# A change to a kernel

A Trainium2 kernel in raw Bass. Each change is traced through the code before it is run; then its result is given, and at the end why.

## The inputs

From the reference program:

~~~python
kernel_name = 'mk_decoder_postln_d2_seqx_r4_f53d2a'
~~~

The reference program's inputs, by name, type and shape:

~~~text
x: float32 [16, 128, 512]
ctx_2048: float32 [16, 128, 512]
pos_BxS2: int32 [16, 128]
itok_BxS_4096_4607: int32 [16, 128]
mask_BxS2_bk0: bool [16, 128]
L0_attn_A_log: float32 [512, 16]
L0_attn_x_proj_w: float32 [32, 512]
L0_attn_x_proj_b: float32 [32]
L0_attn_dt_proj_w: float32 [512, 512]
L0_attn_dt_proj_b: float32 [512]
L0_attn_out_proj_w: float32 [512, 512]
L0_attn_out_proj_b: float32 [512]
L0_xattn_Wq: float32 [2048, 512]
L0_xattn_Wk: float32 [512, 512]
L0_xattn_Wv: float32 [512, 512]
L0_xattn_Wo: float32 [512, 2048]
L0_xattn_q_norm_w: float32 [128]
L0_xattn_k_norm_w: float32 [128]
L0_ffn_W_g: float32 [2048, 512]
L0_ffn_W_u: float32 [2048, 512]
L0_ffn_W_d: float32 [512, 2048]
L1_attn_Wq: float32 [512, 512]
L1_attn_Wk: float32 [128, 512]
L1_attn_Wv: float32 [128, 512]
L1_attn_Wo: float32 [512, 512]
L1_xattn_norm_w: float32 [512]
L1_xattn_wq: float32 [512, 512]
L1_xattn_wk: float32 [512, 512]
L1_xattn_wv: float32 [512, 512]
L1_xattn_wo: float32 [512, 512]
L1_xattn_wg: float32 [512, 512]
L1_ffn_gate_w: float32 [64, 512]
L1_ffn_mask_up_w: float32 [8, 512, 8]
L1_ffn_gate_proj_w: float32 [8, 352, 512]
L1_ffn_up_proj_w: float32 [8, 352, 512]
L1_ffn_down_proj_w: float32 [8, 512, 352]
L1_ffn_inv_map: int32 [8, 8]
~~~

## The kernel

This version passes the check below. Parts that the changes do not touch are left out, as marked.

~~~python
import concourse.bass as bass
from concourse import mybir
from contextlib import ExitStack
F32 = mybir.dt.float32
BF16 = mybir.dt.bfloat16
I32 = mybir.dt.int32
U8 = mybir.dt.uint8
ALU = mybir.AluOpType
ACT = mybir.ActivationFunctionType
AX = mybir.AxisListType
P = 128
SEQS = 16
D = 512
KB = D // P
ROUND = 12582912.0
class Frame:
    def __init__(self, nc, stack):
# ... lines 18 to 23 left out
        self.X = self.sb("X", [P, SEQS, D], F32)
# ... lines 25 to 42 left out
        self.sem, self.per = frame.sem(name), per
    def at(self, s, n=None):
        return s * self.per + (self.per if n is None else n)
class WeightLoader:
    def __init__(self, fr, st, tag, width=2048, buffers=2):
        self.fr = fr
# ... lines 49 to 52 left out
        self.chunks = []
    def add(self, dram, high, low, func=ACT.Copy):
        n = dram.shape[1]
        for a in range(0, n, self.WIDTH):
            b = min(n, a + self.WIDTH)
            self.chunks.append((dram[:, a:b], high[:, a:b], None if low is None else low[:, a:b], func))
    def sync(self, sp, low_done, first=0, last=None):
        for c, (src, _, low, _) in list(enumerate(self.chunks))[first:last]:
# ... lines 61 to 64 left out
    def scalar(self, act, first=0, last=None):
        for c, (src, high, _, func) in list(enumerate(self.chunks))[first:last]:
            act.wait_ge(self.loaded[c % self.N], 16 * (c // self.N + 1))
            act.activation(high, self.stage[c % self.N][:, 0:src.shape[1]], func).then_inc(self.high_done, 1)
    def vector(self, eng, low_done, first=0, last=None):
        if first:
            eng.wait_ge(low_done, first)
        for c, (src, high, low, _) in list(enumerate(self.chunks))[first:last]:
# ... lines 73 to 91 left out
class LayerNorm:
    STEPS = 5
    def __init__(self, fr, st, tag, eps=1e-5):
        self.fr, self.eps = fr, eps
# ... lines 96 to 103 left out
    def vector(self, dve, s, branch, branch_free, factor=None):
        X, c = self.fr.X[:, s, :], self.steps
        if factor is None:
            dve.tensor_tensor(self.r[:, :], branch, X, ALU.add).then_inc(c.sem, 1)
        else:
            dve.scalar_tensor_tensor(self.r[:, :], branch, factor, X, ALU.mult, ALU.add).then_inc(c.sem, 1)
# ... lines 110 to 121 left out
    def vector_end(self, dve, s):
        dve.wait_ge(self.power.sem, self.power.at(s))
        dve.tensor_scalar(self.fr.X[:, s, :], self.r[:, :], self.mv[:, 0:1], self.rstd[:, 0:1],
# ... lines 125 to 130 left out
class QuarterNorm:
    QS = SEQS // 4
    def __init__(self, fr, st, tag, eps=1e-5):
        self.fr, self.eps = fr, eps
# ... lines 135 to 143 left out
    def vector(self, dve, q):
        if q:
            dve.wait_ge(self.aggr.sem, self.aggr.at(q - 1))
        for s in range(self.QS):
            dve.bn_stats(self.stats[:, s, :], self.fr.X[:, self.QS * q + s, :]).then_inc(self.stat.sem, 1)
# ... lines 149 to 160 left out
    def vector_end(self, dve, q):
        dve.wait_ge(self.power.sem, self.power.at(q))
        for s in range(self.QS):
            X = self.fr.X[:, self.QS * q + s, :]
            dve.tensor_scalar(X, X, self.mv[:, s, 0:1], self.rstd[:, s:s + 1], ALU.subtract, ALU.mult).then_inc(self.normed.sem, 1)
class Quantizer:
    STEPS = 5
    def __init__(self, fr, st, tag, least=None):
        self.fr, self.least = fr, least
# ... lines 170 to 176 left out
    def vector(self, dve, s, y, inverse):
        c = self.steps
        dve.tensor_reduce(self.amax[:, :], y, AX.X, ALU.max, apply_absolute_value=True).then_inc(c.sem, 1)
# ... lines 180 to 188 left out
    def scalar(self, act, s):
        act.wait_ge(self.steps.sem, self.steps.at(s, 5))
        act.activation(self.q[:, :], self.t[:, :], ACT.Copy, bias=-ROUND).then_inc(self.steps.sem, 1)
def stage_ffn(fr, w_g, w_u, w_d):
# ... lines 193 to 196 left out
    with ExitStack() as st:
# ... lines 198 to 205 left out
        nchunks = len(wl.chunks)
# ... lines 207 to 259 left out
        def _(dve):
            def pre_statistics(s):
                dve.bn_stats(stats[:, :], fr.X[:, s, :]).then_inc(pre.sem, 1)
# ... lines 263 to 267 left out
            def quantize(s):
                dve.wait_ge(pre_power.sem, pre_power.at(s))
                dve.tensor_scalar(y[:, :], fr.X[:, s, :], mv[:, 0:1], rstd[:, 0:1],
# ... lines 271 to 320 left out
        def _(act):
            def copy_q(s, j):
                act.wait_ge(q_turned.sem, q_turned.at(s))
                act.activation(qT[j][:, :, :].rearrange("p k t -> p (k t)"), ps_q[:, :], ACT.Copy).then_inc(qT_ready.sem, 1)
# ... lines 325 to 330 left out
            def high_part(s, c):
                j = c % 2
                act.wait_ge(turned.sem, turned.at(s, c + 1))
                act.activation(pTh[j][:, :], ps_t[j][:, :], ACT.Copy).then_inc(high.sem, 1)
# ... lines 335 to 404 left out
def stage_moe(fr, w_router, w_groups, inv_map, expert_id, part_mask, out):
# ... lines 406 to 409 left out
    I = IB * P
    R = 3 * GE
# ... lines 412 to 415 left out
    with ExitStack() as st:
# ... lines 417 to 427 left out
        xs = [fr.sb(f"m_xs{j}", [P, D], F32, st) for j in range(2)]
        xTf = [fr.sb(f"m_xTf{j}", [P, KB, P], F32, st) for j in range(2)]
        xTh = fr.sb("m_xTh", [P, KB, T], BF16, st)
        xTl = fr.sb("m_xTl", [P, KB, T], BF16, st)
# ... lines 432 to 448 left out
        aTh = [fr.sb(f"m_aTh{j}", [P, IB, TW], BF16, st) for j in range(2)]
        aTl = [fr.sb(f"m_aTl{j}", [P, IB, TW], BF16, st) for j in range(2)]
        bank = [fr.ps(f"m_bank{j}", [P, 512], F32, st) for j in range(8)]
        ps_g, ps_u, ps_d, ps_m = bank[0:2], bank[2:4], bank[4:6], bank[6:8]
        def part(buf, kind):
            n, size = {"gate": (0, KB * I), "up": (KB * I, KB * I), "down": (2 * KB * I, IB * D),
                       "mover": (2 * KB * I + IB * D, KB * R)}[kind]
            return buf[:, n:n + size].rearrange("p (k n) -> p k n", k=IB if kind == "down" else KB)
        stored = fr.sem("m_stored")
        small = fr.sem("m_small")
        copied = Count(fr, "m_copied")
        x_turned = Count(fr, "m_xturned")
        xTf_ready = Count(fr, "m_xTf")
        xTh_ready = Count(fr, "m_xTh")
        xTl_ready = Count(fr, "m_xTl")
        logit_done = Count(fr, "m_logit")
        logit_read = Count(fr, "m_logitread")
        rt = Count(fr, "m_rt")
        rt_exp = fr.sem("m_rtexp")
        we_turned = fr.sem("m_weturned")
        weT_ready = fr.sem("m_weTready")
        flat_done = fr.sem("m_flat")
        w_loaded = fr.sem("m_wloaded")
        w_high = Count(fr, "m_whigh")
        w_low = Count(fr, "m_wlow")
        cur = Count(fr, "m_cur", 2)
        soft_turned = Count(fr, "m_softturned", 2)
        softT_ready = Count(fr, "m_softTready", 2)
        moved = Count(fr, "m_moved", 2)
        move_high = Count(fr, "m_movehigh", 2)
        move_low = Count(fr, "m_movelow", 2)
        move_mid = Count(fr, "m_movemid", 2)
        move_ready = Count(fr, "m_moveready", 2)
        up_done = Count(fr, "m_up", TQ * IB)
        gated_done = Count(fr, "m_gatedd", TQ * IB)
        prod_done = Count(fr, "m_prodd", TQ * IB)
        a_high = Count(fr, "m_ahigh", TQ * IB)
        a_low = Count(fr, "m_alow", TQ * IB)
        down = Count(fr, "m_down", TQ * 4)
        added = Count(fr, "m_added", TQ * 4)
        pick_ready = fr.sem("m_pickready")
        RT_WE = 7 + 2 * SEQS
        RT_SHIFTED = RT_WE + 6
        block = st.enter_context(nc.Block())
        @block.sync
        def _(sp):
            sp.dma_start(router[:, :, :].rearrange("p k e -> p (k e)"), w_router).then_inc(small, 16)
            sp.dma_start(invi[:, :], inv_map).then_inc(small, 16)
            sp.dma_start(eid[:, :], expert_id).then_inc(small, 16)
            sp.dma_start(pmask[:, :], part_mask).then_inc(small, 16)
            sp.dma_start(stage[:, :], w_groups[0]).then_inc(w_loaded, 16)
            with sp.Fori(1, G) as g:
                sp.wait_ge(w_high.sem, w_high.at(g - 1))
                sp.wait_ge(w_low.sem, w_low.at(g - 1))
                sp.dma_start(stage[:, :], w_groups[g]).then_inc(w_loaded, 16)
            for q in range(TQ):
                sp.wait_ge(ln.normed.sem, ln.normed.at(q))
                sp.dma_start(out[4 * q:4 * q + 4].rearrange("s p d -> p s d"), fr.X[:, 4 * q:4 * q + 4, :]).then_inc(stored, 16)
# ... lines 507 to 514 stand in the diff
                pool.tensor_tensor(xTl[:, :, bass.ds(s * P, P)], xTf[j][:, :, :], xTh[:, :, bass.ds(s * P, P)],
                                   ALU.subtract).then_inc(xTl_ready.sem, 1)
            def w_low_part(g, j):
                pool.wait_ge(w_high.sem, w_high.at(g))
                pool.tensor_tensor(wlo[j][:, :], stage[:, :], wh[j][:, :], ALU.subtract).then_inc(w_low.sem, 1)
            def groups(g, j, last=False):
                for q in range(TQ):
                    for b in range(IB):
                        n = IB * q + b
                        pool.wait_ge(prod_done.sem, prod_done.at(g, n + 1))
                        pool.wait_ge(a_high.sem, a_high.at(g, n + 1))
                        pool.tensor_tensor(aTl[q % 2][:, b, :], prod[n % 2][:, :], aTh[q % 2][:, b, :],
                                           ALU.subtract).then_inc(a_low.sem, 1)
                    if q == 1 and not last:
# ... lines 529 to 543 stand in the diff
                groups(2 * i + 1, 1)
                groups(2 * i + 2, 0)
            groups(G - 1, 1, last=True)
# ... lines 547 to 552 stand in the diff
                               ACT.Copy).then_inc(xTh_ready.sem, 1)
            def w_high_part(g, j):
                act.wait_ge(w_loaded, 16 * g + 16)
                if not isinstance(g, int) or g >= 2:
                    act.wait_ge(down.sem, down.at(g - 2))
                act.activation(wh[j][:, :], stage[:, :], ACT.Copy).then_inc(w_high.sem, 1)
            def group_rows(g, j):
                for h in range(2):
                    act.wait_ge(soft_turned.sem, soft_turned.at(g, h + 1))
                    act.activation(softT[j][:, h * 1024:(h + 1) * 1024],
                                   ps_m[h][0:R, :].bitcast(BF16), ACT.Copy).then_inc(softT_ready.sem, 1)
                for h in range(2):
                    act.wait_ge(moved.sem, moved.at(g, h + 1))
                    act.activation(move_h[:, h, :], ps_m[h][0:R, 0:I], ACT.Copy).then_inc(move_high.sem, 1)
            def groups(g, j, last=False):
                for q in range(TQ):
                    for b in range(IB):
                        n = IB * q + b
                        act.wait_ge(up_done.sem, up_done.at(g, n + 1))
                        act.activation(gated[n % 2][:, :], ps_g[n % 2][:, :], ACT.Silu).then_inc(gated_done.sem, 1)
                        act.wait_ge(prod_done.sem, prod_done.at(g, n + 1))
                        act.activation(aTh[q % 2][:, b, :], prod[n % 2][:, :], ACT.Copy).then_inc(a_high.sem, 1)
                    if q == 0 and not last:
# ... lines 576 to 584 stand in the diff
            act.wait_ge(we_turned, 4)
            for q in range(4):
                act.activation(weT[:, q * 512:(q + 1) * 512], bank[q][0:E, :], ACT.Copy).then_inc(weT_ready, 1)
            act.wait_ge(rt.sem, RT_SHIFTED)
            act.activation(rep[:, :, :], logits[:, :, :], ACT.Exp).then_inc(rt_exp, 1)
            group_rows(0, 0)
            groups(0, 0)
            with act.Fori(0, (G - 2) // 2) as i:
                groups(2 * i + 1, 1)
                groups(2 * i + 2, 0)
            groups(G - 1, 1, last=True)
        @block.vector
        def _(dve):
            def x_float(s, j):
                dve.wait_ge(x_turned.sem, x_turned.at(s))
                dve.tensor_copy(xTf[j][:, :, :].rearrange("p k t -> p (k t)"), bank[j][:, :]).then_inc(xTf_ready.sem, 1)
            def take_logits(s, j):
                dve.wait_ge(logit_done.sem, logit_done.at(s))
                dve.tensor_copy(logits[:, s, :], bank[2 + j][:, 0:E]).then_inc(logit_read.sem, 1)
            dve.wait_ge(small, 64)
            dve.tensor_copy(invf[:, :], invi[:, :]).then_inc(pick_ready, 1)
            dve.wait_ge(pick_ready, 1)
            dve.tensor_scalar(wrap[:, :], invf[:, :], 0.0, float(E), ALU.is_lt, ALU.mult).then_inc(pick_ready, 1)
            dve.wait_ge(pick_ready, 2)
            dve.tensor_tensor(invf[:, :], invf[:, :], wrap[:, :], ALU.add).then_inc(pick_ready, 1)
            dve.wait_ge(pick_ready, 3)
            dve.tensor_scalar(pick[:, :], invf[:, :], eid[:, 0:1], None, ALU.is_equal).then_inc(pick_ready, 2)
            x_float(0, 0)
            with dve.Fori(0, (SEQS - 2) // 2) as i:
                x_float(2 * i + 1, 1)
                take_logits(2 * i, 0)
                x_float(2 * i + 2, 0)
                take_logits(2 * i + 1, 1)
            x_float(SEQS - 1, 1)
            take_logits(SEQS - 2, 0)
            take_logits(SEQS - 1, 1)
            n = [0]
            def step(ins):
                ins.then_inc(rt.sem, 1)
                n[0] += 1
            def wait():
                dve.wait_ge(rt.sem, n[0])
            def wide(v, k):
                return v.unsqueeze(2).broadcast_to([P, v.shape[1], k])
            dve.wait_ge(logit_read.sem, SEQS)
            step(dve.tensor_reduce(col[:, 0:SEQS], logits[:, :, :], AX.X, ALU.max))
            wait()
            step(dve.tensor_tensor(logits[:, :, :], logits[:, :, :], wide(col[:, 0:SEQS], E), ALU.subtract))
            step(dve.memset(rep[:, 0, 0:1], 0.0))
            dve.wait_ge(rt_exp, 1)
            step(dve.tensor_reduce(col[:, 0:SEQS], score[:, :, :], AX.X, ALU.add))
            wait()
            step(dve.reciprocal(col2[:, 0:SEQS], col[:, 0:SEQS]))
            wait()
            step(dve.tensor_tensor(score[:, :, :], score[:, :, :], wide(col2[:, 0:SEQS], E), ALU.mult))
            wait()
            for s in range(SEQS):
                step(dve.max(top[:, s, :], score[:, s, :]))
            wait()
            for s in range(SEQS):
                step(dve.match_replace(rep[:, s, :], top[:, s, :], score[:, s, :], -1.0))
            wait()
            step(dve.scalar_tensor_tensor(score[:, :, :], rep[:, :, :], 0.0, score[:, :, :], ALU.is_lt, ALU.mult))
            assert n[0] == RT_WE
            dve.wait_ge(flat_done, 2)
            dve.wait_ge(rt.sem, RT_WE)
            for h in range(2):
                step(dve.tensor_copy(score[:, 8 * h:8 * h + 8, :].rearrange("p s e -> p (s e)"), bank[4 + h][:, :]))
            wait()
            step(dve.tensor_reduce(weight[:, :, :].rearrange("p s g -> p (s g)"),
                                   score[:, :, :].rearrange("p s (g e) -> p (s g) e", g=G), AX.X, ALU.add))
            step(dve.tensor_scalar(rep[:, :, :], score[:, :, :], 0.0, -1e9, ALU.is_equal, ALU.mult))
            wait()
            step(dve.tensor_tensor(logits[:, :, :], rep[:, :, :], score[:, :, :], ALU.add))
            wait()
            grouped = logits[:, :, :].rearrange("p s (g e) -> p (s g) e", g=G)
            dve.tensor_reduce(col[:, :], grouped, AX.X, ALU.max).then_inc(logit_read.sem, 1)
            dve.wait_ge(logit_read.sem, SEQS + 1)
            step(dve.tensor_tensor(grouped, grouped, wide(col[:, :], GE), ALU.subtract))
            assert n[0] == RT_SHIFTED, n
            dve.wait_ge(rt_exp, 2)
            exps = rep[:, :, :].rearrange("p s (g e) -> p (s g) e", g=G)
            step(dve.tensor_reduce(col[:, :], exps, AX.X, ALU.add))
            wait()
            step(dve.reciprocal(col2[:, :], col[:, :]))
            wait()
            step(dve.tensor_tensor(exps, exps, wide(col2[:, :], GE), ALU.mult))
            wait()
            for k in (0, 2):
                step(dve.tensor_copy(soft3[:, :, :, k, :].rearrange("p s g e -> p (s g) e"), exps))
# ... lines 675 to 678 left out
            def group_rows(g, j):
                if not isinstance(g, int) or g >= 1:
# ... lines 681 to 691 left out
            def add_tile(g, q, t, j):
                s = 4 * q + t
                dve.wait_ge(down.sem, down.at(g, s + 1))
                dve.scalar_tensor_tensor(fr.X[:, s, :], ps_d[t % 2][:, :], cur_weight[j][:, s:s + 1],
                                         fr.X[:, s, :], ALU.mult, ALU.add).then_inc(added.sem, 1)
# ... lines 697 to 721 left out
            with dve.Fori(0, (G - 2) // 2) as i:
# ... lines 723 to 732 left out
        def _(pe):
            def turn_x(s, j):
                pe.wait_ge(copied.sem, copied.at(s))
                if not isinstance(s, int) or s >= 2:
                    pe.wait_ge(xTh_ready.sem, xTh_ready.at(s - 2))
                for k in range(KB):
                    mm = pe.transpose(bank[j][:, k * P:(k + 1) * P], xs[j][:, k * P:(k + 1) * P], fr.ident[:, :])
                mm.then_inc(x_turned.sem, 1)
            def route(s, j):
                pe.wait_ge(xTf_ready.sem, xTf_ready.at(s))
                if not isinstance(s, int) or s >= 2:
# ... lines 744 to 747 left out
            def group_rows(g, j):
                pe.wait_ge(cur.sem, cur.at(g, 1))
                for h in range(2):
                    if h == 0 and (not isinstance(g, int) or g >= 1):
# ... lines 752 to 812 left out
            with pe.Fori(1, (SEQS - 2) // 2) as i:
# ... lines 814 to 830 left out
            pe.wait_ge(xTl_ready.sem, SEQS)
            group_rows(0, 0)
            groups(0, 0, first=True)
            with pe.Fori(0, (G - 2) // 2) as i:
# ... lines 835 to 839 left out
def rope_tables(fr, positions, freqs, norms, tables, wl, wlow):
# ... lines 841 to 846 left out
    with ExitStack() as st:
# ... lines 848 to 855 left out
        QS = SEQS // 4
# ... lines 857 to 926 left out
def stage_xattn(fr, positions, freqs, norms, ctxT, wq, wk, wv, wo, tables):
# ... lines 928 to 931 left out
    with ExitStack() as st:
# ... lines 933 to 943 left out
        xs = fr.sb("a_xs", [P, D], F32, st)
# ... lines 945 to 977 left out
        nchunks = len(wl.chunks)
        ctx_loaded = Count(fr, "a_ctxloaded", 16)
        tab_loaded = [Count(fr, f"a_tabloaded{j}", 16) for j in range(2)]
        copied = Count(fr, "a_copied")
        x_turned = Count(fr, "a_xturned")
        x_high = Count(fr, "a_xhigh")
        x_low = Count(fr, "a_xlow")
# ... lines 985 to 1013 left out
        def turns(turn, eng):
            turn(0, 0, first=True)
            with eng.Fori(0, (SEQS - 4) // 2) as i:
# ... lines 1017 to 1021 left out
        def late(s, k):
            return not isinstance(s, int) or s >= k
        @block.sync
        def _(sp):
# ... lines 1026 to 1038 left out
            with sp.Fori(1, SEQS // 2) as i:
# ... lines 1040 to 1043 left out
        def _(pool):
            def x_copy(n):
                if late(n, 1):
                    pool.wait_ge(x_turned.sem, x_turned.at(n - 1))
                pool.tensor_copy(xs[:, :], fr.X[:, n, :]).then_inc(copied.sem, 1)
# ... lines 1049 to 1091 left out
        def _(act):
            def x_high_part(n, j):
                act.wait_ge(x_turned.sem, x_turned.at(n))
                act.activation(xTh[j][:, :, :].rearrange("p k t -> p (k t)"), ps_o[:, :], ACT.Copy).then_inc(x_high.sem, 1)
            def c_high_part(n, j):
# ... lines 1097 to 1099 left out
                act.activation(cTh[j][:, :, :].rearrange("p k t -> p (k t)"), cf[:, :], ACT.Copy).then_inc(c_high.sem, 1)
            def turned_high(n, g, j):
                if g == 0:
                    return
                for c in (2 * g - 2, 2 * g - 1):
                    act.wait_ge(turned.sem, turned.at(n, c + 1))
                    src = ps_t[c % 2][:, :]
                    if c < QC:
                        act.activation(kTh[j][:, :, c * P:(c + 1) * P], src.rearrange("p (h t) -> p h t", h=4),
                                       ACT.Copy).then_inc(t_high.sem, 1)
                    else:
                        act.activation(qTh[:, 4 * (c - QC):4 * (c - QC) + 4, :].rearrange("p h t -> p (h t)"), src,
                                       ACT.Copy).then_inc(t_high.sem, 1)
            def chunks(n, g, j):
                for c in (2 * g, 2 * g + 1):
                    act.wait_ge(proj.sem, proj.at(n, c + 1))
                    if c < 6:
                        if c or late(n, 1):
                            act.wait_ge(summed.sem, summed.at(n, c) if c else summed.at(n - 1))
                        act.activation(sq[:, :], ps_p[c % 2][:, :], ACT.Square).then_inc(squared.sem, 1)
                    else:
                        act.activation(vh[j][:, c - 6, :], ps_p[c % 2][:, :], ACT.Copy).then_inc(v_high.sem, 1)
# ... lines 1122 to 1130 left out
            def attn_high(s, g):
# ... lines 1132 to 1134 left out
                act.activation(aTh[:, 4 * g:4 * g + 4, :].rearrange("p h t -> p (h t)"), ps_v[:, :], ACT.Copy).then_inc(a_high.sem, 1)
            def prob_high(s, g):
                for k in range(2):
                    act.wait_ge(p_turned.sem, p_turned.at(s, 2 * g + k + 1))
                    act.activation(pTh[:, k, :], ps_t[k][:, :], ACT.Copy).then_inc(p_high.sem, 1)
            def turn(s, p, first=False, last=False, last_x=False):
                for g in range(4):
# ... lines 1142 to 1146 left out
                    if not last:
                        turned_high(s + 1, g, 1 - p)
                        chunks(s + 1, g, 1 - p)
# ... lines 1150 to 1158 left out
            for g in range(4):
                turned_high(0, g, 0)
                chunks(0, g, 0)
# ... lines 1162 to 1165 left out
        def _(dve):
            def x_low_part(n, j):
                dve.wait_ge(x_high.sem, x_high.at(n))
                dve.tensor_tensor(xTl[j][:, :, :].rearrange("p k t -> p (k t)"), ps_o[:, :],
                                  xTh[j][:, :, :].rearrange("p k t -> p (k t)"), ALU.subtract).then_inc(x_low.sem, 1)
# ... lines 1171 to 1184 left out
            def chunks(n, g, j):
                for c in (2 * g, 2 * g + 1):
                    r = c % 2
                    if c >= 6:
                        dve.wait_ge(v_high.sem, v_high.at(n, c - 5))
                        dve.tensor_tensor(vl[j][:, c - 6, :], ps_p[r][:, :], vh[j][:, c - 6, :], ALU.subtract).then_inc(v_low.sem, 1)
                        continue
                    if c == 0:
                        dve.wait_ge(tab_loaded[j].sem, (n - j) * 8 + 16)
                    dve.wait_ge(squared.sem, squared.at(n, c + 1))
                    kind = 2 if c == 0 else 1 if c == 1 else 0
                    cosw, sinw = tab[j][:, 2 * kind, :], tab[j][:, 2 * kind + 1, :]
                    src = ps_p[r][:, :].rearrange("p (h d) -> p h d", h=4)
                    m = mul[r][:, :].rearrange("p (h d) -> p h d", h=4)
                    o = rot[r][:, :].rearrange("p (h d) -> p h d", h=4)
                    if c >= 2 or late(n, 1):
                        dve.wait_ge(turned.sem, turned.at(n, c - 1) if c >= 2 else turned.at(n - 1, 5 + c))
                    if c or late(n, 1):
                        dve.wait_ge(summed_e.sem, summed_e.at(n, c) if c else summed_e.at(n - 1))
                    dve.tensor_reduce(ss[:, :], sq[:, :].rearrange("p (h d) -> p h d", h=4), AX.X, ALU.add).then_inc(summed.sem, 1)
                    dve.tensor_tensor(m, src, cosw.unsqueeze(1).broadcast_to([P, 4, HD]), ALU.mult)
                    dve.wait_ge(summed.sem, summed.at(n, c + 1))
                    if c or late(n, 1):
                        dve.wait_ge(power.sem, power.at(n, c) if c else power.at(n - 1))
                    dve.tensor_scalar(sse[:, :], ss[:, :], 1.0 / HD if c < QC else 1.0, EPS if c < QC else HD * EPS,
                                      ALU.mult, ALU.add).then_inc(summed_e.sem, 1)
                    dve.tensor_tensor(o[:, :, 0:64], src[:, :, 64:128], sinw[:, 0:64].unsqueeze(1).broadcast_to([P, 4, 64]), ALU.mult)
                    dve.tensor_tensor(o[:, :, 64:128], src[:, :, 0:64], sinw[:, 64:128].unsqueeze(1).broadcast_to([P, 4, 64]),
                                      ALU.mult).then_inc(rope_mul.sem, 1)
            def maxima(s, g, p):
# ... lines 1215 to 1217 left out
                dve.tensor_reduce(top[:, :], ps_s[:, :, :].rearrange("p b (h t) -> p (b h) t", h=2), AX.X, ALU.max).then_inc(topped.sem, 1)
# ... lines 1219 to 1234 left out
                                  aTh[:, 4 * g:4 * g + 4, :].rearrange("p h t -> p (h t)"), ALU.subtract).then_inc(a_low.sem, 1)
            def prob_low(s, g):
                for k in range(2):
                    dve.wait_ge(p_high.sem, p_high.at(s, 2 * g + k + 1))
                    dve.tensor_tensor(pTl[:, k, :], ps_t[k][:, :], pTh[:, k, :], ALU.subtract).then_inc(p_low.sem, 1)
            def end(s):
                dve.wait_ge(out_done.sem, out_done.at(s))
                ln.vector(dve, s, ps_o[:, :], out_read.sem)
            def turn(s, p, first=False, last=False, last_x=False):
                for g in range(4):
                    maxima(s, g, p)
                    normalize(s, g)
                    if g:
                        attn_low(s, g - 1)
                    elif not first:
                        attn_low(s - 1, 3)
                    if not last:
                        turned_low(s + 1, g, 1 - p)
                        chunks(s + 1, g, 1 - p)
                    if g == 2 and not first:
                        ln.vector_end(dve, s - 1)
                    if g == 3 and not last_x:
                        x_low_part(s + 2, p)
                    prob_low(s, g)
                    if g == 1 and not first:
                        end(s - 1)
            for j in range(2):
                x_low_part(j, j)
            for g in range(4):
                turned_low(0, g, 0)
                chunks(0, g, 0)
                wl.vector(dve, wlow, g * nchunks // 4, (g + 1) * nchunks // 4)
            turns(turn, dve)
            attn_low(SEQS - 1, 3)
            end(SEQS - 1)
            ln.vector_end(dve, SEQS - 1)
        @block.tensor
        def _(pe):
            def three(out, a, b, start, stop):
                pe.matmul(out, a[0], b[0], start=start, stop=False)
                pe.matmul(out, a[0], b[1], start=False, stop=False)
                return pe.matmul(out, a[1], b[0], start=False, stop=stop)
            def turn_x(n, j):
                pe.wait_ge(copied.sem, copied.at(n))
                if late(n, 3):
                    pe.wait_ge(out_read.sem, out_read.at(n - 3))
                elif late(n, 1):
                    pe.wait_ge(x_low.sem, x_low.at(n - 1))
                for k in range(KB):
                    mm = pe.transpose(ps_o[:, k * P:(k + 1) * P], xs[:, k * P:(k + 1) * P], fr.ident[:, :])
                mm.then_inc(x_turned.sem, 1)
            def turn_chunks(n, g, j):
                if g == 0:
                    return
                for c in (2 * g - 2, 2 * g - 1):
                    r = c % 2
                    pe.wait_ge(roped.sem, roped.at(n, 2 * c + 2))
                    if c >= 2:
                        pe.wait_ge(t_low.sem, t_low.at(n, c - 1))
                    for k in range(4):
                        mm = pe.transpose(ps_t[r][:, k * P:(k + 1) * P], rot[r][:, k * P:(k + 1) * P], fr.ident[:, :])
                    mm.then_inc(turned.sem, 1)
            def chunks(n, g, j):
                for c in (2 * g, 2 * g + 1):
                    out = ps_p[c % 2][:, :]
                    if c in (0, 6):
                        pe.wait_ge(c_low.sem, c_low.at(n))
                    if c == 1:
                        pe.wait_ge(x_low.sem, x_low.at(n))
                    if c >= 2:
                        pe.wait_ge(rope_mul.sem, rope_mul.at(n, c - 1))
                    elif late(n, 1):
                        pe.wait_ge(v_low.sem, v_low.at(n - 1, c + 1))
                    a = (cTh[j], cTl[j]) if c in (0, 6) else (xTh[j], xTl[j])
                    b = (wkh, wkl) if c < 2 else (wvh, wvl) if c >= 6 else (wqh, wql)
                    at = 512 * (c - QC) if 2 <= c < 6 else 0
                    for k in range(KB):
                        mm = three(out, [x[:, k, :] for x in a], [w[:, k, at:at + 512] for w in b], k == 0, k == KB - 1)
                    mm.then_inc(proj.sem, 1)
            def scores(s, g, p):
                pe.wait_ge(t_low.sem, t_low.at(s, QC + g + 1))
                if g or late(s, 1):
                    pe.wait_ge(exps.sem, exps.at(s, g) if g else exps.at(s - 1))
                for h in range(GH):
                    q = 4 * g + h
                    mm = three(ps_s[:, h // 2, (h % 2) * 256:(h % 2 + 1) * 256], (qTh[:, q, :], qTl[:, q, :]),
                               (kTh[p][:, g, :], kTl[p][:, g, :]), True, True)
                mm.then_inc(scored.sem, 1)
            def turn_probs(s, g, low_of):
                pe.wait_ge(normed.sem, normed.at(s, g + 1))
                if low_of is not None:
                    pe.wait_ge(t_low.sem, low_of)
                for k in range(2):
                    for h in range(GH):
                        mm = pe.transpose(ps_t[k][:, h * P:(h + 1) * P], prob[:, h, k * P:(k + 1) * P], fr.ident[:, :])
                    mm.then_inc(p_turned.sem, 1)
            def values(s, g, p):
                pe.wait_ge(p_low.sem, p_low.at(s, 2 * g + 2))
                if g == 0:
                    pe.wait_ge(v_low.sem, v_low.at(s))
                if g or late(s, 1):
                    pe.wait_ge(a_low.sem, a_low.at(s, g) if g else a_low.at(s - 1))
                for k in range(2):
                    cols = slice(g * HD, (g + 1) * HD)
                    mm = three(ps_v[:, :], (vh[p][:, k, cols], vl[p][:, k, cols]), (pTh[:, k, :], pTl[:, k, :]), k == 0, k == 1)
                mm.then_inc(pv.sem, 1)
            def project(s):
                pe.wait_ge(a_low.sem, a_low.at(s))
                pe.wait_ge(x_low.sem, min(s + 3, SEQS) if isinstance(s, int) else x_low.at(s + 2))
                for h in range(16):
                    mm = three(ps_o[:, :], (aTh[:, h, :], aTl[:, h, :]), (woh[:, h, :], wol[:, h, :]), h == 0, h == 15)
                mm.then_inc(out_done.sem, 1)
            def turn(s, p, first=False, last=False, last_x=False):
                for g in range(4):
                    scores(s, g, p)
                    if g == 1 and not first:
                        project(s - 1)
                    if g:
                        values(s, g - 1, p)
                    elif not first:
                        values(s - 1, 3, 1 - p)
                    low_of = t_low.at(s) if first and g == 0 else None
                    if not last:
                        turn_chunks(s + 1, g, 1 - p)
                        if g:
                            low_of = t_low.at(s + 1, 2 * g)
                        chunks(s + 1, g, 1 - p)
                    if g == 3 and not last_x:
                        turn_x(s + 2, p)
                    turn_probs(s, g, low_of)
            turn_x(0, 0)
            turn_x(1, 1)
            for g in range(4):
                turn_chunks(0, g, 0)
                chunks(0, g, 0)
            pe.wait_ge(wlow, nchunks)
            turns(turn, pe)
            values(SEQS - 1, 3, 1)
            project(SEQS - 1)
def late(s, k):
    return not isinstance(s, int) or s >= k
def three(pe, out, a, b, start, stop):
    pe.matmul(out, a[0], b[0], start=start, stop=False)
    pe.matmul(out, a[0], b[1], start=False, stop=False)
    return pe.matmul(out, a[1], b[0], start=False, stop=stop)
def following(s, g, p):
    return (s, g + 1, p) if g < 3 else (s + 1, 0, 1 - p)
def pipeline(turn, eng):
    turn(0, 0, first=True)
    with eng.Fori(0, (SEQS - 4) // 2) as i:
        turn(2 * i + 1, 1)
        turn(2 * i + 2, 0)
    turn(SEQS - 3, 1)
    turn(SEQS - 2, 0, last_x=True)
    turn(SEQS - 1, 1, last=True, last_x=True)
class HeadCore:
    GH, HW = 4, 32
    def __init__(self, fr, st, tag, key_groups, scale):
        self.fr, self.KG, self.SCALE = fr, key_groups, scale
        sb, ps = fr.sb, fr.ps
        self.qTh = [sb(f"{tag}_qTh{j}", [P, 4, P], BF16, st) for j in range(2)]
        self.qTl = [sb(f"{tag}_qTl{j}", [P, 4, P], BF16, st) for j in range(2)]
        self.kdh = [sb(f"{tag}_kdh{j}", [P, key_groups, 4, P], BF16, st) for j in range(2)]
        self.kdl = [sb(f"{tag}_kdl{j}", [P, key_groups, 4, P], BF16, st) for j in range(2)]
        self.vh = [sb(f"{tag}_vh{j}", [P, key_groups * P], BF16, st) for j in range(2)]
        self.vl = [sb(f"{tag}_vl{j}", [P, key_groups * P], BF16, st) for j in range(2)]
        self.prob = [sb(f"{tag}_prob{j}", [P, 4, P], F32, st) for j in range(2)]
        self.top = sb(f"{tag}_top", [P, 4], F32, st)
        self.shift = [sb(f"{tag}_shift{j}", [P, 4], F32, st) for j in range(2)]
        self.total = [sb(f"{tag}_total{j}", [P, 16], F32, st) for j in range(2)]
        self.rtotal = sb(f"{tag}_rtotal", [P, 16], F32, st)
        self.pTh = [sb(f"{tag}_pTh{j}", [P, 4, P], BF16, st) for j in range(2)]
        self.pTl = [sb(f"{tag}_pTl{j}", [P, 4, P], BF16, st) for j in range(2)]
        self.o = sb(f"{tag}_o", [P, D], F32, st)
        self.ps_s = [ps(f"{tag}_pss{j}", [P, 512], F32, st) for j in range(2)]
        self.ps_t = [ps(f"{tag}_pst{j}", [P, 512], F32, st) for j in range(2)]
        self.ps_v = ps(f"{tag}_psv", [P, 512], F32, st)
        self.diag = Count(fr, f"{tag}_diag")
        self.q_ready = Count(fr, f"{tag}_qready")
        self.k_ready = Count(fr, f"{tag}_kready")
        self.v_ready = Count(fr, f"{tag}_vready")
        self.scored = Count(fr, f"{tag}_scored", 4)
        self.topped = Count(fr, f"{tag}_topped", 4)
        self.shifted = Count(fr, f"{tag}_shifted", 4)
        self.exps = Count(fr, f"{tag}_exps", 4)
        self.turned = Count(fr, f"{tag}_turned", 4)
        self.high = Count(fr, f"{tag}_high", 4)
        self.low = Count(fr, f"{tag}_low", 4)
        self.pv = Count(fr, f"{tag}_pv", 4)
# ... lines 1424 to 1471 left out
    def high_part(self, act, s, g):
# ... lines 1473 to 1475 left out
        act.activation(self.pTh[g % 2][:, :, :].rearrange("p h t -> p (h t)"), self.ps_t[g % 2][:, :],
                       ACT.Copy).then_inc(self.high.sem, 1)
    def maxima(self, dve, s, g):
# ... lines 1479 to 1481 left out
        dve.tensor_reduce(self.top[:, :], self.ps_s[g % 2][:, :].rearrange("p (h t) -> p h t", h=4), AX.X,
# ... lines 1483 to 1500 left out
def stage_bitattn(fr, w_q, w_k, w_v, w_o, rope, causal):
    nc = fr.nc
    NQ, NK = 512, 128
    with ExitStack() as st:
        ln = LayerNorm(fr, st, "b")
        core = HeadCore(fr, st, "b", 1, HeadCore.HW ** -0.5)
# ... lines 1507 to 1579 left out
        def _(act):
            for n, (a, size) in enumerate(zip(starts, sizes)):
                act.wait_ge(prep, 9 + 2 * n + 2)
                act.activation(Wi[:, a:a + size], W[:, a:a + size], ACT.Copy, bias=-ROUND).then_inc(wdone, 1)
            def copy_x(n, j):
                act.wait_ge(x_turned.sem, x_turned.at(n))
                act.activation(xT[j][:, :, :].rearrange("p k t -> p (k t)"), ps_x[:, 0:256].bitcast(BF16), ACT.Copy).then_inc(xT_ready.sem, 1)
            def values(n, j):
                act.wait_ge(k_mul.sem, k_mul.at(n))
                act.activation(core.vh[j][:, :], ps_k[:, NK:2 * NK], ACT.Copy, scale=sc[j][:, 2:3]).then_inc(v_high.sem, 1)
            def turned_high(n, j):
                act.wait_ge(q_turned.sem, q_turned.at(n))
                act.activation(core.qTh[j][:, :, :].rearrange("p g t -> p (g t)"), ps_x[:, :], ACT.Copy).then_inc(q_high.sem, 1)
                act.wait_ge(k_turned.sem, k_turned.at(n))
                act.wait_ge(core.diag.sem, 4)
                for g in range(4):
                    rows = slice(32 * g, 32 * g + 32)
                    a = act.activation(core.kdh[j][rows, 0, g, :], ps_k[rows, 0:P], ACT.Copy)
                a.then_inc(k_high.sem, 1)
            def turn(s, p, first=False, last=False, last_x=False):
                for g in range(4):
# ... lines 1601 to 1608 left out
                    if g == 1 and not first:
                        act.wait_ge(o_turned.sem, o_turned.at(s - 1))
                        act.activation(oT[:, :, :].rearrange("p k t -> p (k t)"), ps_x[:, 0:256].bitcast(BF16), ACT.Copy).then_inc(oT_ready.sem, 1)
# ... lines 1612 to 1627 left out
            act.activation(oT[:, :, :].rearrange("p k t -> p (k t)"), ps_x[:, 0:256].bitcast(BF16), ACT.Copy).then_inc(oT_ready.sem, 1)
        @block.vector
        def _(dve):
# ... lines 1631 to 1636 left out
            for k, (a, size) in enumerate(zip(starts, sizes)):
                step(dve.tensor_reduce(wsum[:, k:k + 1], W[:, a:a + size], AX.X, ALU.add, apply_absolute_value=True))
# ... lines 1639 to 1652 left out
            def quantize_x(k, j):
# ... lines 1654 to 1657 left out
                qx.vector(dve, k, fr.X[:, k, :], inv[:, j:j + 1])
# ... lines 1659 to 1731 left out
        def _(pe):
# ... lines 1733 to 1769 left out
            def turn_output(s):
                pe.wait_ge(qo.steps.sem, qo.steps.at(s))
                pe.wait_ge(xT_ready.sem, min(s + 3, SEQS) if isinstance(s, int) else xT_ready.at(s + 2))
# ... lines 1773 to 1776 left out
            def branch(s):
                pe.wait_ge(oT_ready.sem, oT_ready.at(s))
                pe.wait_ge(q_mul.sem, min(s + 3, SEQS) if isinstance(s, int) else q_mul.at(s + 2))
# ... lines 1780 to 1815 left out
def stage_memory(fr, ctxT, w_q, w_k, w_v, w_o, w_g, norm, mask_row, mask_col):
    nc = fr.nc
    EPS = 1e-6
    with ExitStack() as st:
        ln = LayerNorm(fr, st, "c")
        core = HeadCore(fr, st, "c", 4, 1.0)
# ... lines 1822 to 1828 left out
        nchunks = len(wl.chunks)
# ... lines 1830 to 1888 left out
        def _(sp):
# ... lines 1890 to 1898 left out
            with sp.Fori(1, SEQS) as s:
# ... lines 1900 to 1934 left out
        def _(act):
            wl.scalar(act)
            def context_high(n, j):
# ... lines 1938 to 1940 left out
                act.activation(cTh[j][:, :], cf[:, :], ACT.Copy).then_inc(c_high.sem, 1)
            def squares(n):
# ... lines 1943 to 1945 left out
                act.activation(sq[:, :], fr.X[:, n, :], ACT.Square, accum_out=ssq[:, :]).then_inc(squared.sem, 1)
            def high(dst, src, before, at, done):
                act.wait_ge(before.sem, before.at(at))
                act.activation(dst, src, ACT.Copy).then_inc(done.sem, 1)
            def values(n, j):
                act.wait_ge(proj.sem, proj.at(n, 2))
                act.wait_ge(mcur_ready.sem, mcur_ready.at(n))
                act.activation(core.vh[j][:, :], ps_p[1][:, :], ACT.Copy, scale=mv[j][:, 0:1]).then_inc(v_high.sem, 1)
            def keys(n, j):
# ... lines 1955 to 1957 left out
                act.activation(krow[:, :], ps_p[0][:, :], ACT.Copy).then_inc(k_row.sem, 1)
                values(n, j)
            def queries(n, j):
# ... lines 1961 to 1963 left out
                act.activation(qrow[:, :], ps_p[0][:, :], ACT.Copy, scale=HeadCore.HW ** -0.5).then_inc(q_row.sem, 1)
# ... lines 1965 to 1969 left out
            def keys_high(n, j):
                act.wait_ge(k_turned.sem, k_turned.at(n))
                act.wait_ge(core.diag.sem, 5)
                for h in range(4):
                    rows = slice(32 * h, 32 * h + 32)
                    a = act.activation(core.kdh[j][rows, :, h, :], ps_x[rows, :].rearrange("p (c t) -> p c t", c=4), ACT.Copy)
# ... lines 1976 to 2011 left out
        def _(dve):
# ... lines 2013 to 2021 left out
            def norm_apply(n):
# ... lines 2023 to 2025 left out
                dve.scalar_tensor_tensor(xn[:, :], fr.X[:, n, :], rstd[:, 0:1], normw[:, :], ALU.mult, ALU.mult).then_inc(xn_ready.sem, 1)
# ... lines 2027 to 2092 left out
        def _(pe):
# ... lines 2094 to 2135 left out
            def turn_output(s):
                pe.wait_ge(core.o_ready.sem, core.o_ready.at(s))
                pe.wait_ge(n_low.sem, min(s + 3, SEQS) if isinstance(s, int) else n_low.at(s + 2))
                turn_rows(core.o, o_turned)
            def branch(s):
                pe.wait_ge(o_low.sem, o_low.at(s))
                pe.wait_ge(k_row.sem, min(s + 3, SEQS) if isinstance(s, int) else k_row.at(s + 2))
                pe.wait_ge(q_row.sem, min(s + 2, SEQS) if isinstance(s, int) else q_row.at(s + 1))
# ... lines 2144 to 2187 left out
def stage_ssm(fr, x_in, xT, w_dt, b_dt, w_x, b_x, w_out, b_out, a_log, bc_dram):
    nc = fr.nc
    N = a_log.shape[1] // KB
    TQ, QS = 4, 4
    TW = QS * P
    WS = 4
    with ExitStack() as st:
# ... lines 2195 to 2201 left out
        nchunks = len(wl.chunks)
# ... lines 2203 to 2229 left out
        x_low = Count(fr, "s_xlow")
# ... lines 2231 to 2250 left out
        def steps(eng, q, first, last, step):
            with eng.Fori(first, last) as i:
# ... lines 2253 to 2261 left out
        def _(sp):
# ... lines 2263 to 2278 left out
            for q in range(TQ):
                def step(t, n, k):
                    j = k % 2
                    tok = slice(q * TW, (q + 1) * TW)
                    for buf, sem, row, used in ((bt[j], b_loaded[j], n, driven), (ct[j], c_loaded[j], n + N, read_out)):
                        if not isinstance(t, int) or t >= 2:
# ... lines 2285 to 2289 left out
                if q == 0:
                    for s in range(TQ):
                        sp.dma_start(fr.X[:, QS * s:QS * s + QS, :],
# ... lines 2293 to 2298 left out
        def _(pool):
            for j in range(2):
                pool.memset(decay[j][:, :, :], 0.0).then_inc(cleared, 1)
            def front(q):
# ... lines 2303 to 2305 left out
                pool.tensor_tensor(xl[:, :, :], xf[q % 2][:, :, :], xh[:, :, :], ALU.subtract).then_inc(x_low.sem, 1)
# ... lines 2307 to 2311 left out
            for q in range(TQ):
                def step(t, n, k):
                    pool.wait_ge(b_loaded[k % 2], 8 * (t - k % 2) + 16)
                    if not isinstance(t, int) or t >= WS:
# ... lines 2316 to 2331 left out
        def _(act):
            act.wait_ge(loaded, 64)
            act.activation(nega[:, :, :], nega[:, :, :], ACT.Exp).then_inc(exp_a, 1)
            def x_high_part(q):
# ... lines 2336 to 2338 left out
                act.activation(xh[:, :, :], xf[q % 2][:, :, :], ACT.Copy).then_inc(x_high.sem, 1)
# ... lines 2340 to 2358 left out
            def y_high_part(q):
# ... lines 2360 to 2362 left out
                for m in range(KB):
                    act.activation(yh[:, m, :], ps_y[m][:, :], ACT.Copy).then_inc(y_high.sem, 1)
# ... lines 2365 to 2371 left out
            for q in range(TQ):
                def step(t, n, k):
# ... lines 2374 to 2376 left out
                    if not isinstance(t, int) or t >= 2:
# ... lines 2378 to 2397 left out
        def _(dve):
# ... lines 2399 to 2408 left out
            def add_bias(q):
                if q == 0:
                    dve.wait_ge(rows_loaded, 16 * TQ)
                for s in range(QS):
                    X = fr.X[:, QS * q + s, :]
                    dve.tensor_tensor(X, X, bout[:, :], ALU.add).then_inc(biased.sem, 1)
            def add_branch(q, sequences):
                for s in sequences:
                    X = fr.X[:, QS * q + s, :]
                    dve.wait_ge(biased.sem, biased.at(q, s + 1))
                    dve.wait_ge(out_done.sem, out_done.at(q, s + 1))
                    dve.tensor_tensor(X, X, ps_o[s % 2][:, :], ALU.add).then_inc(added.sem, 1)
# ... lines 2421 to 2458 left out
        def _(pe):
            def project_bc(q):
                pe.wait_ge(x_low.sem, x_low.at(q))
# ... lines 2462 to 2564 left out
    G, I = i["L1_ffn_gate_proj_w"].shape[:2]
# ... lines 2566 to 2596 left out
        fr = Frame(nc, stack)
# ... lines 2598 to 2616 left out
~~~

## The check

Each version is built for the chip and then run in the instruction-level simulator with its race detector on. The run must end, and the outputs must be finite and agree with the reference within bounds. A version can fail by a data race, a semaphore race, a deadlock, NaN or inf, wrong values, a read of memory that it has not written, or a refusal by the build. The simulator fills memory that was never written with NaN and refuses most reads of bytes that still belong to an earlier tile. The race detector takes semaphore waits and drains, with what follows from them, as order. Queue order serves between TensorE's matmuls and transposes, except in the row-tile case below; on another engine it does not order a compute instruction's write after an earlier compute instruction's read, whatever the distance. It also counts as data races, when nothing orders them, two engines on one PSUM bank and 32-partition quadrant, reads included; two matmuls from different row tiles of one tiling mode into one bank and quadrant; and two Pool instructions in which different Q7 cores both read or both write the same 16 partitions, the cores being counted from each operand's start partition. A wait on an engine's compute instruction covers its earlier compute instructions. Most reads of SBUF or PSUM bytes last written under another tensor's name are refused, padding included.

## Change 1, to the kernel above

~~~diff
--- before.py
+++ after.py
@@ -507,8 +507,6 @@
             sp.wait_ge(stored, 16 * TQ)
         @block.gpsimd
         def _(pool):
-            def copy(s, j):
-                pool.tensor_copy(xs[j][:, :], fr.X[:, s, :]).then_inc(copied.sem, 1)
             def x_low(s, j):
                 pool.wait_ge(xTf_ready.sem, xTf_ready.at(s))
                 pool.wait_ge(xTh_ready.sem, xTh_ready.at(s))
@@ -529,15 +527,9 @@
                         w_low_part(g + 1, 1 - j)
                     if q and last:
                         ln.gpsimd(pool, q - 1)
-            copy(0, 0)
-            copy(1, 1)
-            with pool.Fori(0, (SEQS - 2) // 2) as i:
+            with pool.Fori(0, SEQS // 2) as i:
                 for j in range(2):
-                    s = 2 * i + j
-                    x_low(s, j)
-                    copy(s + 2, j)
-            x_low(SEQS - 2, 0)
-            x_low(SEQS - 1, 1)
+                    x_low(2 * i + j, j)
             w_low_part(0, 0)
             groups(0, 0)
             with pool.Fori(0, (G - 2) // 2) as i:
@@ -547,6 +539,8 @@
             ln.gpsimd(pool, TQ - 1)
         @block.scalar
         def _(act):
+            def copy(s, j):
+                act.activation(xs[j][:, :], fr.X[:, s, :], ACT.Copy).then_inc(copied.sem, 1)
             def x_high_slot(s, j):
                 act.wait_ge(xTf_ready.sem, xTf_ready.at(s))
                 act.activation(xTh[:, :, bass.ds(s * P, P)], bank[j][:, :].rearrange("p (k t) -> p k t", k=KB),
@@ -576,9 +570,14 @@
                         w_high_part(g + 1, 1 - j)
                     if q == 2 and not last:
                         group_rows(g + 1, 1 - j)
-            with act.Fori(0, SEQS // 2) as i:
-                x_high_slot(2 * i, 0)
-                x_high_slot(2 * i + 1, 1)
+            copy(0, 0)
+            copy(1, 1)
+            with act.Fori(0, (SEQS - 2) // 2) as i:
+                for j in range(2):
+                    x_high_slot(2 * i + j, j)
+                    copy(2 * i + j + 2, j)
+            x_high_slot(SEQS - 2, 0)
+            x_high_slot(SEQS - 1, 1)
             w_high_part(0, 0)
             act.wait_ge(rt.sem, 3)
             act.activation(score[:, :, :], logits[:, :, :], ACT.Exp).then_inc(rt_exp, 1)
~~~

### Trace

1. The diff, hunk by hunk.
 - Hunk 1 removes `copy` from the Pool queue. It wrote `xs[j]`, read `fr.X[:, s, :]` and incremented `copied`.
 - Hunk 2 drops the Pool calls `copy(0, 0)`, `copy(1, 1)` and `copy(s + 2, j)`. The loop becomes `Fori(0, SEQS // 2)` with only `x_low(2 * i + j, j)`, and the two tail calls are folded into it.
 - Hunk 3 adds `copy` on ScalarE as `act.activation(xs[j], fr.X[:, s, :], ACT.Copy)` with the same increment of `copied`.
 - Hunk 4 interleaves `x_high_slot(2 * i + j, j)` with `copy(2 * i + j + 2, j)` over `(SEQS - 2) // 2` trips on ScalarE, with two copies in front and two slots behind.
 - No shape, PSUM bank number or allocation changes.

2. Trip counts. SEQS = 16.
 - Pool: i = 0..7, j = 0..1, so s = 0..15 and 16 increments of `xTl_ready`. This meets `pe.wait_ge(xTl_ready.sem, SEQS)`.
 - ScalarE: copies 0 and 1, then i = 0..6 gives slots 0..13 and copies 2..15, then slots 14 and 15. `copied` ends at 16 and `xTh_ready` at 16.
 - The parity of j matches s in every call, since 2i + j + 2 has the parity of j. The counts close.

3. Legality of the new operand. ScalarE reads and writes SBUF. Source and destination are both F32 [128, 512], and a Copy with no scale or bias keeps the value within fp32 arithmetic. `fr.X` was written under its own name by earlier stages, and the Pool copy in this block read the same bytes. No later writer is close: `add_tile` writes `fr.X` only after `down`, which needs the transposed input, which needs `x_turned`, hence `copied`. Closed.

4. Does the cross-engine cycle still start? ScalarE issues copies 0 and 1 with no wait, so `copied` reaches 2. TensorE `turn_x(0, 0)` waits for `copied.at(0)` = 1 and `turn_x(1, 1)` for 2. VectorE `x_float(0, 0)` waits for `x_turned` 1 and makes `xTf_ready` 1. ScalarE slot 0 waits for `xTf_ready` 1, then copy 2 makes `copied` 3. `turn_x(2, 0)` needs `copied` 3 and `xTh_ready.at(0)` = 1, both already produced. Slot 1 needs `xTf_ready` 2, which follows from copy 1. Nothing on ScalarE waits for something its own later copy must feed, as far as the printed lines show. The cycle makes progress.

5. Can copy 2 overwrite `xs[0]` while TensorE still reads it? Copy 2 follows slot 0 on ScalarE. Slot 0 has `act.wait_ge(xTf_ready.sem, xTf_ready.at(s))` with value 1. That increment comes from `x_float(0)`, behind `dve.wait_ge(x_turned.sem, x_turned.at(s))`, and the increment of `x_turned` is on the last transpose of `turn_x(0)`. So the reads are finished. At the middle, copy 8 follows slot 6 with `xTf_ready` 7, hence `x_turned` 7. At the end, copy 15 follows slot 13 with 14. The wait in `x_high_slot` closes this one.

6. `bank[j]`: VectorE reads it in `x_float`, ScalarE in `x_high_slot`. ScalarE waits for `xTf_ready` of the same s, so the two reads do not overlap. `turn_x(s + 2)` waits for `xTh_ready.at(s)`, which stands behind both. This bank reuse does not depend on who issues the copy. Closed.

7. The moved copy took program order with it. On Pool the old order was `x_low(s, j)` then `copy(s + 2, j)`, and a wait on an engine's compute instruction covers its earlier compute instructions. So the old `copied` value s + 3 also meant that the Pool read of `xTf[j]` in `x_low(s, j)` had finished. Who needed that? The next writer of `xTf[j]` is VectorE `x_float(s + 2, j)`, `dve.tensor_copy(xTf[j]...)`. Its only direct wait is `x_turned.at(s + 2)`.

8. Old path for s = 0: Pool `x_low(0, 0)` reads `xTf[0]`; Pool `copy(2, 0)` makes `copied` 3; TensorE `turn_x(2, 0)` waits for 3 and makes `x_turned` 3; VectorE `x_float(2, 0)` writes `xTf[0]`. That ordered the Pool read before the VectorE write.

9. New path for s = 0: `copied` 3 comes from ScalarE, after `x_high_slot(0, 0)`. ScalarE waits only for `xTf_ready` there and never for `xTl_ready`. `turn_x(2, 0)`, printed in full, waits for `copied` 3 and `xTh_ready` 1, both from ScalarE. VectorE before `x_float(2, 0)` runs `x_float(1, 1)` with `x_turned` 2 and `take_logits(0, 0)` with `logit_done` 1. None names `xTl_ready`, the one semaphore raised by `x_low`.

10. Could another TensorE wait restore the order? `route` prints `pe.wait_ge(xTf_ready.sem, ...)` and then a condition for s >= 2; the lines behind it and part of the TensorE loop are left out. `take_logits` only shows that `route(0)` finished. At s = 0 that condition is not met, so its hidden wait is not passed. The visible `pe.wait_ge(xTl_ready.sem, SEQS)` comes after the whole input phase, with value 16. No printed line orders the pair.

11. Concretely: after slot 0 completes, `xTh_ready` is 1 and Pool may start `pool.tensor_tensor(xTl..., xTf[0], xTh..., ALU.subtract)`. Meanwhile ScalarE performs copy 2, TensorE four transposes, and VectorE may write `xTf[0]` for sequence 2. The Pool read of `xTf[0]` and the VectorE write touch the same bytes on two engines. The Trainium skill's GPSIMD engine reference puts two-input elementwise work on Pool at about half VectorE's speed, and Pool can fall further behind with each trip because nothing holds the other engines back. The same pair stands at a middle trip (`x_low(6, 0)` against `x_float(8, 0)`) and at the last reuse (`x_low(13, 1)` against `x_float(15, 1)`). Any shared-port lock gives no semaphore order.

12. Remaining places. `xTf[j]` is also read by TensorE `route(s)`; `take_logits(s)` precedes `x_float(s + 2)` on VectorE and waits for `logit_done.at(s)`, so that read is covered. `xTh` slots are separate for each s, so Pool reads there meet no later write. `xTl` slots are separate too. `w_low_part(0, 0)` still waits for `w_high.at(0)`, and ScalarE issues `w_high_part(0, 0)` after its slots. The semaphore waits stay monotone with one incrementing engine each, so no semaphore race appears.

13. Weighing. The copy itself, `xs[j]`, `bank[j]`, the counts and progress all close. The fault is the lost ordering between Pool's `x_low(s, j)` read of `xTf[j]` and VectorE's `x_float(s + 2, j)` write, first at s = 0. The detector goes by semaphore order, so it should report this even where the timing happens to be kind; wrong values in `xTl` would only be a later effect. The forecast is a data race, with the left-out TensorE lines as the only doubt.

Verdict before the run: it fails with a data race (chance of passing: 5 in 100).

### Result

The version failed with a data race.

~~~text
RaceCondition: Single-core race (core 0)
WRITE(m_xTf0) without proper synchronization with prior op READ(m_xTf0) which is Pool instruction #534, but this WRITE is only synchronized with Pool instructions through #533.
Prior Instruction I-13718 :  PL TensorTensor out=[dt.bfloat16@m_xTl_set:R[Pool_tmp_13725][[8192, 128], [2048, 4], [1, 128]]] in=[dt.float32@m_xTf0_set:[[512, 128], [1, 512]], dt.bfloat16@m_xTh_set:R[Pool_tmp_13723][[8192, 128], [2048, 4], [1, 128]]] op=AluOpType.subtract  update:S[m_xTl]++1
Current Instruction I-14398 : DVE TensorCopy wait:S[m_xturned]>=R[DVE_tmp_14395] out=[dt.float32@m_xTf0_set:[[512, 128], [1, 512]]] in=[dt.float32@m_bank0_set:[[512, 128], [1, 512]]]  update:S[m_xTf]++1
~~~

## Trying a fix

Step 7 found it, and steps 8 and 9 give the paths: Pool #534 is the `m_xTf0` read in `x_low`, while DVE's `x_float` write is ordered only through #533. Repair: ScalarE waits for `xTl_ready` before each later `copy`, which restores the chain through `copied` and `x_turned`.

~~~diff
--- before.py
+++ after.py
@@ -576,4 +576,5 @@
                 for j in range(2):
                     x_high_slot(2 * i + j, j)
+                    act.wait_ge(xTl_ready.sem, xTl_ready.at(2 * i + j))
                     copy(2 * i + j + 2, j)
             x_high_slot(SEQS - 2, 0)
~~~

Copy s + 2 now stands behind `x_low(s)`, so `x_float(s + 2)` does too, for both buffers and up to s = 13. The waits run from 1 to 14 and Pool supplies 16. No cycle arises: `x_low(s)` needs only `xTf_ready` and `xTh_ready` of the same s, both raised earlier. The remaining risk is a second fault in left-out lines, which is small because the old Pool order is restored. Chance of passing: 94 in 100.

The patched version passed the check.

The pass confirms that the wait for `xTl_ready` closes this race and that no second fault shows in the simulator; the patched version was not run on a chip. It cures the fault and keeps the copy on ScalarE. It gives up an overlap: the copy for s + 2, and with it the next `x_high_slot`, waits for Pool's `x_low(s, j)`. The wait could instead stand in `x_float` for s of 2 and above, before the write itself.

## Why change 1 failed

The deciding rule is the check's own: semaphore waits and drains, with what follows from them, give order, and a wait on an engine's compute instruction covers its earlier compute instructions. Before the change, Pool's queue put `x_low(s, j)` in front of the copy, so `copied` carried the order. A chip can be harmed: the Trainium skill's architecture page calls unsynchronized concurrent access to the same memory by independent engines a real hazard. How often Pool is late enough there is not run.

The trace in hindsight. The forecast was right. Step 7 decided it, by asking what order the moved copy had carried; steps 8 and 9 give the old and new chains, and step 11 names the pair for buffer 0. The failing result settles the doubt in steps 10 and 13: the left-out TensorE lines did not restore the order. Step 11's middle and last pairs, s = 6 and s = 13, are counted correctly but no message shows them singly. Step 12's closure of the TensorE reads in `route` rests partly on left-out lines; the patched version's pass agrees with it.

To carry over. When an instruction moves to another engine's queue, list the earlier instructions on the old queue that its semaphore increment also covered. For each buffer they read, find what still orders the next writer after that read, and for each buffer they write, what still orders the next reader or writer after that write. A direct wait or a chain of waits through other engines will do.
